# A change to a kernel

A Trainium2 kernel in raw Bass. Each change is traced through the code before it is run; then its result is given, and at the end why.

## The inputs

The reference program's inputs, by name, type and shape:

~~~text
x: float32 [16, 112, 256]
ctx_1024: float32 [16, 375, 256]
mask_1x1xSxS2_ik0: int32 [1, 1, 112, 375]
L0_attn_Wq: float32 [256, 256]
L0_attn_bq: float32 [256]
L0_attn_Wk: float32 [256, 256]
L0_attn_bk: float32 [256]
L0_attn_Wv: float32 [256, 256]
L0_attn_bv: float32 [256]
L0_attn_Wo: float32 [256, 256]
L0_attn_bo: float32 [256]
L0_attn_W_cross: float32 [16, 16, 16]
L0_attn_shift_weights: float32 [16, 8]
L0_attn_gate: float32 [16]
L0_xattn_w_q: float32 [256, 256]
L0_xattn_w_k: float32 [256, 256]
L0_xattn_w_v: float32 [256, 256]
L0_xattn_w_o: float32 [256, 256]
L0_ffn_w_gate: float32 [704, 256]
L0_ffn_w_up: float32 [704, 256]
L0_ffn_w_down: float32 [256, 704]
~~~

## The kernel

This version passes the check below. Parts that the changes do not touch are left out, as marked.

~~~python
from contextlib import ExitStack
import concourse.bass as bass
from concourse import mybir
F32 = mybir.dt.float32
BF16 = mybir.dt.bfloat16
F16 = mybir.dt.float16
I32 = mybir.dt.int32
U32 = mybir.dt.uint32
ALU = mybir.AluOpType
ACT = mybir.ActivationFunctionType
AX = mybir.AxisListType
P = 128
B, S, D = 16, 112, 256
SC = 375
H, HD = 16, 16
PAIRS = H // 2
GROUPS, GH = 4, 4
KC = 3
CK = SC // KC
DT = D // P
VW = 32
MS = 8
I = 704
IH = I // 2
IC = 6
ILAST = I - (IC - 1) * P
GU = 2 * I // P
BLK = 16
NEG = -1.0e30
EPS = 1e-5
SCALE = float(HD) ** -0.5
TIE = 1.0 + 2.0 ** -22
ROUND = 0.75 * 2.0 ** 23
FIRST_FULL, LAST_FULL = 5, 12
ITERS = (LAST_FULL - FIRST_FULL + 1) // 2
SCORE_ORDER = ["A0", "A1", "A2", "A3", "X0", "X1", "X2", "X3", "X4", "X5", "X6", "X7", "X8", "X9", "X10", "X11",
               "X12", "X13", "X14", "X15"]
PROB_ORDER = ["X0.0", "X0.1", "X0.2", "X1.0", "X1.1", "X1.2", "A0", "X2.0", "A1", "X2.1", "A2", "X2.2", "A3",
              "X3.0", "X3.1", "X3.2"]
MISC_ORDER = ["hT0", "hT1", "q", "down", "A.mT", "k", "X.xT", "v", "gate0", "up0", "gate1", "up1", "A.out",
              "A.att", "K0", "A.o", "X.out", "V0", "X.att", "K1", "A.xT", "V1", "X.mT", "X.o", "A.q", "V2"]
STAGES = {"front": 2, "selfa": 1, "context": 1, "cross": 0, "crosspv": -1, "ctail": -1, "ffn": -2, "ftail": -3}
STAGE_OF = {label: stage for stage, labels in (
    ("front", "q k v"), ("context", "K0 K1 V0 V1 V2"), ("ctail", "X.out X.att X.o"),
    ("ffn", "X.xT gate0 up0 gate1 up1"), ("ftail", "hT0 hT1 down")) for label in labels.split()}
QUANT_AFTER = {-2: [0, 1]}
QUANT_WITHIN = {-1: [2, 3], 0: [4, 5], 1: [6, 7]}
TURN_AFTER = {-1: ["gu0", "gu1", "gu2"], 0: ["gu3", "gu4"], 1: ["gu5"], 2: ["dn0", "dn1", "dn2"]}
PREP = {"prep": ["wq", "bq"], **{f"after{i}": labels for i, labels in TURN_AFTER.items()}}
def stage_of(label):
    if label in STAGE_OF:
        return STAGE_OF[label]
    if label[0] == "A":
        return "selfa"
    return "crosspv" if label[1].isdigit() and "." in label else "cross"
class Batch:
    def __init__(self, k, c):
        self.k, self.c = k, c
    def times(self, per, plus=0):
        n = per * self.c + plus
        return n if self.k is None else self.k * (2 * per) + n
    def round(self, per, plus=0):
        n = per * (self.c // 2) + plus
        return n if self.k is None else self.k * per + n
    def __add__(self, n):
        return Batch(self.k, self.c + n)
    @property
    def par(self):
        return self.c % 2
def stages(i):
    return {name: i + d for name, d in STAGES.items() if i.k is not None or 0 <= (i + d).c < B}
PHASES = ["prep"]
for _i in range(-2, B + 3):
    PHASES += [_i, f"after{_i}"]
class Ring:
    def __init__(self, order, full, taken, prep=False):
        self.order, self.full, self.taken = order, full, taken
        self.first, n = {}, 0
        self.labels = {}
        for ph in PHASES:
            if isinstance(ph, str):
                labels = PREP.get(ph, []) if prep else []
            else:
                live = stages(Batch(None, ph))
                labels = [x for x in order if stage_of(x) in live]
            self.first[ph], self.labels[ph] = n, labels
            n += len(labels)
    def at(self, slot, label):
        if isinstance(slot, str):
            n = self.first[slot] + self.labels[slot].index(label)
            return n % 2, n // 2
        n = self.first[slot.c] + self.labels[slot.c].index(label)
        if slot.k is None:
            return n % 2, n // 2
        return n % 2, slot.k * len(self.order) + n // 2
    def wait_free(self, eng, slot, label, after=()):
        bank, _ = self.at(slot, label)
        need = {}
        for x, more in [(label, 0)] + [(x, 1) for x in after]:
            p, before = self.at(slot, x)
            static = self.at(Batch(None, slot.c) if isinstance(slot, Batch) else slot, x)[1] + more
            if p not in need or static > need[p][0]:
                need[p] = (static, before + more)
        for p, (static, count) in need.items():
            if static > 0:
                eng.wait_ge(self.taken[p], count)
        return bank
    def wait_full(self, eng, slot, label):
        bank, before = self.at(slot, label)
        eng.wait_ge(self.full[bank], before + 1)
        return bank
    def wait_taken(self, eng, slot, label):
        bank, before = self.at(slot, label)
        eng.wait_ge(self.taken[bank], before + 1)
class Chain:
    def __init__(self, sem, per):
        self.sem, self.per, self.n = sem, per, 0
    def done(self, ins):
        ins.then_inc(self.sem, 1)
        self.n += 1
    def wait(self, eng, batch):
        eng.wait_ge(self.sem, batch.times(self.per, self.n))
    def end(self):
        assert self.n == self.per, (self.sem, self.n, self.per)
        self.n = 0
def decoder_layer(nc, x, xT, ctxT, mask, wq, wkT, wvT, woT, bq, bk, bv, bo, wc, shift, gate,
                  xwqT, xwkT, xwvT, xwoT, wgu, wd, out):
    with ExitStack() as ctx:
        def sb(name, shape, dt=F32):
            return ctx.enter_context(nc.sbuf_tensor(name, shape, dt))
        def sem(name):
            return ctx.enter_context(nc.semaphore(name))
# ... lines 133 to 142 left out
        move_a = sb("move_a", [P, H, S], BF16)
        mT = sb("mT", [H, 2, S])
        half = sb("half", [S, 1])
        wq_n = sb("wq_n", [P, DT, D])
# ... lines 147 to 158 left out
        bo_s = sb("bo_s", [S, D])
        wc_s = sb("wc_s", [P, DT, HD])
        shift_s = sb("shift_s", [P, DT, MS])
        gate_s = sb("gate_s", [P, DT])
        row_i = sb("row_i", [P, 1], I32)
        rowf_i = sb("rowf_i", [P, 3], I32)
        rowf = sb("rowf", [P, 3])
        lag_i = sb("lag_i", [P, HD, MS], I32)
        lag = sb("lag", [P, HD, MS])
        head_i = sb("head_i", [P, P // HD], I32)
        headsel = sb("headsel", [P, P // HD])
        odd = sb("odd", [P, 2])
        mix = sb("mix", [P, DT, HD])
        mixt = sb("mixt", [P, HD, MS])
        sig = sb("sig", [P, DT])
        sige = sb("sige", [P, DT])
        blockdiag = sb("blockdiag", [P, DT, P // HD, HD])
        wgu_n = sb("wgu_n", [P, GU, D])
        wd_n = sb("wd_n", [P, DT, I])
# ... lines 178 to 190 left out
        xk_parts = sb("xk_parts", [P, 2, 2, DT, SC], F16)
        aQ = sb("aQ", [P, 2, PAIRS, 2, S], F16)
        aK = sb("aK", [P, 2, PAIRS, S], F16)
        xQ = sb("xQ", [P, 2, PAIRS, 2, S], F16)
        xK = sb("xK", [P, 2, PAIRS, SC], F16)
        aV = sb("aV", [S, 2, H, VW])
        xV = sb("xV", [CK, 2, KC, H, VW])
# ... lines 198 to 204 left out
        rsum = sb("rsum", [S, 2, H])
        att = sb("att", [S, 2, H, HD])
        aattT = sb("aattT", [P, DT, S])
        xattT = sb("xattT", [P, DT, S])
# ... lines 209 to 225 left out
        NB = max(2 * D, I) // BLK
# ... lines 227 to 233 left out
        def scratch(name, width):
            return nc.dram_tensor(name, (2, 2, DT, 4, 2 * HD, width), F16, kind="Internal").ap()
        aq_dram, ak_dram = scratch("aq_dram", 2 * S), scratch("ak_dram", S)
        xq_dram, xk_dram = scratch("xq_dram", 2 * S), scratch("xk_dram", SC)
        def bank(name):
            return ctx.enter_context(nc.psum_tensor(name, [P, 512], F32))
# ... lines 240 to 243 left out
        def pair(name):
            return [sem(f"{name}0"), sem(f"{name}1")]
        scores = Ring(SCORE_ORDER, pair("score_full"), pair("score_taken"))
        probs = Ring(PROB_ORDER, pair("prob_full"), pair("prob_taken"))
        miscs = Ring(MISC_ORDER, pair("misc_full"), pair("misc_taken"), prep=True)
        w_mix, w_qk, w_x, w_gu, w_dn, w_mask = (sem(n) for n in ("w_mix", "w_qk", "w_x", "w_gu", "w_dn", "w_mask"))
        xT_in, x_in, ctx_in = pair("xT_in"), pair("x_in"), pair("ctx_in")
        aq_out, ak_out, xq_out, xk_out = sem("aq_out"), sem("ak_out"), sem("xq_out"), sem("xk_out")
        aq_in, ak_in, xq_in, xk_in = pair("aq_in"), pair("ak_in"), pair("xq_in"), pair("xk_in")
        y_out = pair("y_out")
        consts = sem("consts")
# ... lines 255 to 277 left out
        def run(eng, prep, after, slot):
            prep()
            for i in range(-2, FIRST_FULL):
                slot(Batch(None, i))
                after(i)
            with eng.Fori(0, ITERS) as k:
                slot(Batch(k, FIRST_FULL))
                slot(Batch(k, FIRST_FULL + 1))
            for i in range(LAST_FULL + 1, B + 3):
                slot(Batch(None, i))
        def wait_if(eng, s, value):
            if not (isinstance(value, int) and value <= 0):
                eng.wait_ge(s, value)
        @block.sync
        def _(sp):
            def prep():
                for t in range(DT):
                    heads = slice(t * (P // HD), (t + 1) * (P // HD))
                    sp.dma_start(shift_s[:, t, :], shift[heads, :].unsqueeze(1).to_broadcast([P // HD, HD, MS])).then_inc(w_mix, 16)
                    sp.dma_start(gate_s[:, t:t + 1], gate[heads, :].unsqueeze(1).to_broadcast([P // HD, HD, 1])).then_inc(w_mix, 16)
                sp.dma_start(wc_s[:], wc.rearrange("(t p) g -> p t g", p=P)).then_inc(w_mix, 16)
                sp.dma_start(wq_n[:], wq.rearrange("(t p) d -> p t d", p=P)).then_inc(w_mix, 16)
                sp.dma_start(bq_n[:], bq).then_inc(w_mix, 16)
                load_xT(Batch(None, 0))
                sp.dma_start(wkT_s[:], wkT.rearrange("(t p) d -> p t d", p=P)).then_inc(w_qk, 16)
                sp.dma_start(bk_s[:], bk).then_inc(w_qk, 16)
                sp.dma_start(wvT_s[:], wvT.rearrange("(t p) d -> p t d", p=P)).then_inc(w_qk, 16)
                sp.dma_start(bv_s[:], bv.partition_broadcast(S)).then_inc(w_qk, 16)
                sp.dma_start(bo_s[:], bo.partition_broadcast(S)).then_inc(w_qk, 16)
                sp.dma_start(mask_i, mask).then_inc(w_mask, 16)
                sp.dma_start(mask_t_i[H:P, :], mask).then_inc(w_mask, 16)
                load_x(Batch(None, 0))
                sp.dma_start(wgu_n[:], wgu.rearrange("(t p) d -> p t d", p=P)).then_inc(w_gu, 16)
            def after(i):
                if i != -2:
                    return
                load_xT(Batch(None, 1))
                load_ctx(Batch(None, 0))
                for dst, src in ((woT_s, woT), (xwqT_s, xwqT), (xwkT_s, xwkT), (xwvT_s, xwvT)):
                    sp.dma_start(dst[:], src.rearrange("(t p) d -> p t d", p=P)).then_inc(w_x, 16)
                sp.dma_start(wd_n[:], wd.rearrange("(t p) d -> p t d", p=P)).then_inc(w_dn, 16)
                sp.dma_start(xwoT_s[:], xwoT.rearrange("(t p) d -> p t d", p=P)).then_inc(w_x, 16)
            def load_xT(b):
                sp.dma_start(xT_s[:, b.par], xT.rearrange("(t p) s -> p t s", p=P)[:, :, bass.ds(b.times(S), S)]).then_inc(xT_in[b.par], 16)
            def load_x(b):
                sp.dma_start(x_s[:, b.par], x[bass.ds(b.times(S), S), :]).then_inc(x_in[b.par], 16)
            def load_ctx(b):
                sp.dma_start(ctxT_s[:, b.par], ctxT.rearrange("(t p) s -> p t s", p=P)[:, :, bass.ds(b.times(SC), SC)]).then_inc(ctx_in[b.par], 16)
            def put(b, parts, dram, out_sem, in_sem, key):
                wait_if(sp, in_sem[b.par], b.round(64))
                sp.nop(nofuse=True)
                src = parts[:, b.par].rearrange("p r t s -> p (r t) s" if key else "p r t a s -> p (r t) (a s)")
                sp.dma_start(dram[b.par].rearrange("r t j d s -> (j d) (r t) s"), src).then_inc(out_sem, 16)
            def get(b, dram, packed, out_sem, in_sem, used, key):
                sp.wait_ge(out_sem, b.times(16, 16))
                sp.nop(nofuse=True)
                wait_if(sp, used, b.times(GROUPS, -GROUPS))
                sp.nop(nofuse=True)
                for r in range(4):
                    part = r % 2 if key else r // 2
                    src = dram[b.par, part].rearrange("t j d s -> d (t j) s")
                    dst = packed[32 * r:32 * r + 32, b.par]
                    dst = dst if key else dst.rearrange("p j a s -> p j (a s)")
                    sp.dma_start(dst, src).then_inc(in_sem[b.par], 16)
            def slot(i):
                live = stages(i)
                if (i.k is not None or 0 <= (i + 3).c < B) and (i.k is not None or i.c >= -1):
                    b = i + 3
                    miscs.wait_full(sp, i + -1, "v")
                    sp.nop(nofuse=True)
                    load_xT(b)
                if i.k is not None or 1 <= (i + 2).c < B:
                    b = i + 2
                    wait_if(sp, xres_ready, b.times(1, -1))
                    sp.nop(nofuse=True)
                    load_x(b)
                    if i.k is not None or i.c >= 0:
                        miscs.wait_full(sp, i + -1, "V2")
                        sp.nop(nofuse=True)
                    load_ctx(b)
                if "front" in live:
                    b = live["front"]
                    sp.wait_ge(ak_lo, b.times(1, 1))
                    sp.nop(nofuse=True)
                    put(b, ak_parts, ak_dram, ak_out, ak_in, True)
                    sp.wait_ge(aq_lo, b.times(2, 2))
                    sp.nop(nofuse=True)
                    put(b, aq_parts, aq_dram, aq_out, aq_in, False)
                    get(b, ak_dram, aK, ak_out, ak_in, apv_done, True)
                    get(b, aq_dram, aQ, aq_out, aq_in, apv_done, False)
                if "ftail" in live:
                    b = live["ftail"]
                    sp.wait_ge(x_ready[2], b.times(1, 1))
                    sp.nop(nofuse=True)
                    sp.dma_start(out[bass.ds(b.times(S), S), :], y[:, b.par]).then_inc(y_out[b.par], 16)
                if "context" in live:
                    sp.wait_ge(xk_lo, live["context"].times(2, 2))
                    sp.nop(nofuse=True)
                    put(live["context"], xk_parts, xk_dram, xk_out, xk_in, True)
                    get(live["context"], xk_dram, xK, xk_out, xk_in, xpv_done, True)
                if "selfa" in live:
                    sp.wait_ge(xq_lo, live["selfa"].times(2, 2))
                    sp.nop(nofuse=True)
                    put(live["selfa"], xq_parts, xq_dram, xq_out, xq_in, False)
                    get(live["selfa"], xq_dram, xQ, xq_out, xq_in, xpv_done, False)
            run(sp, prep, after, slot)
            for s in y_out:
# ... lines 385 to 388 left out
        def _(pool):
            def prep():
                pool.iota(row_i[:], pattern=[[0, 1]], base=0, channel_multiplier=1).then_inc(rows, 1)
                pool.iota(lag_i[:], pattern=[[1, HD], [-1, MS]], base=0, channel_multiplier=0).then_inc(rows, 1)
                pool.iota(head_i[:], pattern=[[1, P // HD]], base=0, channel_multiplier=0).then_inc(rows, 1)
                for tile in (ident, identb, causal4, shift_a, move_x, move_a, negeye):
                    pool.memset(tile[:], 0.0).then_inc(consts, 1)
# ... lines 396 to 416 left out
            def residual(b):
                pool.wait_ge(x_in[b.par], b.round(16, 16))
                wait_if(pool, x_ready[0], b.times(1, -1))
                pool.tensor_tensor(xres[:, b.par], x_s[:, b.par], bo_s[:], ALU.add).then_inc(xres_ready, 1)
            def keep_x1(b):
                pool.wait_ge(x_ready[0], b.times(1, 1))
                wait_if(pool, x_ready[1], b.times(1, -1))
                pool.nop(nofuse=True)
                pool.tensor_copy(x1kept[:, b.par], x1[:, b.par]).then_inc(kept, 1)
            def diagonal(i, b, g, cross):
                if g == 0:
                    miscs.wait_taken(pool, i, "X.mT" if cross else "A.mT")
                n, dst, done = (1, move_x, xdiag_ready) if cross else (0, move_a, adiag_ready)
                heads = slice(GH * g, GH * g + GH)
                pool.tensor_tensor(dst[0:H, heads, :], mT[:, n].unsqueeze(1).to_broadcast([H, GH, S]),
                                   negeye[:, heads].unsqueeze(2).to_broadcast([H, GH, S]), ALU.mult).then_inc(done, 1)
            def power(n, b):
                pool.wait_ge(var_ready[n], b.times(1, 1))
                pool.tensor_tensor(rstd[:, n], veps[:, n], half[:], ALU.pow).then_inc(rstd_ready[n], 1)
            def slot(i):
                live = stages(i)
                fr, a, kv, c, p, ct, f, ft = (live.get(n) for n in STAGES)
                if c:
                    keep_x1(c)
                if a:
                    residual(a)
                    for g in range(GROUPS):
                        diagonal(i, a, g, False)
                if ft:
                    power(2, ft)
                if a:
                    power(0, a)
                if ct:
                    power(1, ct)
                if c:
                    diagonal(i, c, 0, True)
                    diagonal(i, c, 1, True)
                    diagonal(i, c, 2, True)
                    diagonal(i, c, 3, True)
            run(pool, prep, lambda i: None, slot)
        @block.scalar
        def _(act):
            def copy(dst, src, **kw):
                return act.activation(dst, src, ACT.Identity, **kw)
            def prep():
                act.wait_ge(w_mix, 16 * 7)
                act.activation(sige[:], gate_s[:], ACT.Exp, scale=-1.0).then_inc(gate_exp, 1)
                m = miscs.wait_full(act, "prep", "wq")
                copy(wqT_s[:], misc[m][:].rearrange("p (t o) -> p t o", t=DT)).then_inc(miscs.taken[m], 1)
                act.wait_ge(w_qk, 16 * 5)
                act.wait_ge(consts, 19)
                act.wait_ge(odd_ready, 1)
            def turned_weights(i):
                for label in TURN_AFTER.get(i, ()):
# ... lines 471 to 478 left out
                    if f < 2:
                        copy(wdT[:, 2 * f:2 * f + 2, :], v).then_inc(miscs.taken[m], 1)
                    else:
                        copy(wdT[:, 4, :], v[:, 0, :])
                        copy(wdT[0:ILAST, 5, :], v[0:ILAST, 1, :]).then_inc(miscs.taken[m], 1)
            def exp_self(i, b, g):
                m = probs.wait_full(act, i, f"A{g}")
                wait_if(act, apv_done, b.times(GROUPS, g - 1))
                act.activation(aP[:, g % 2], prob[m][0:S, 0:GH * S].rearrange("p (h q) -> p h q", h=GH),
                               ACT.Exp).then_inc(probs.taken[m], 1)
            def exp_cross(i, b, g, c):
                if c == 0:
                    wait_if(act, xpv_done, b.times(GROUPS, g - 1))
                m = probs.wait_full(act, i, f"X{g}.{c}")
                act.activation(xP[:, g % 2, c], prob[m][0:CK, 0:GH * S].rearrange("p (h q) -> p h q", h=GH),
                               ACT.Exp).then_inc(probs.taken[m], 1)
            def q_hi(i, b):
                miscs.wait_taken(act, i, "q")
                wait_if(act, aq_out, b.times(16, -16))
                for a in range(2):
                    copy(aq_parts[:, b.par, 0, :, a, :], qf[:, b.par], scale=odd[:, a:a + 1]).then_inc(aq_hi, 1)
            def k_hi(i, b):
                miscs.wait_taken(act, i, "k")
                wait_if(act, ak_out, b.times(16, -16))
                copy(ak_parts[:, b.par, 0], kf[:]).then_inc(ak_hi, 1)
            def ctxk_hi(i, b, t):
                m = miscs.wait_full(act, i, f"K{t}")
                wait_if(act, xk_lo, b.times(2, t - 1))
                copy(kcf[:, t], misc[m][:, 0:SC]).then_inc(miscs.taken[m], 1)
                miscs.wait_taken(act, i, f"K{t}")
                if t == 0:
                    wait_if(act, xk_out, b.times(16, -16))
                copy(xk_parts[:, b.par, 0, t], kcf[:, t]).then_inc(xk_hi, 1)
            def ctxv(i, b, c):
                m = miscs.wait_full(act, i, f"V{c}")
                wait_if(act, xpv_done, b.times(GROUPS, -GROUPS))
                copy(xV[:, b.par, c, :, 0:HD], misc[m][0:CK, 0:D].rearrange("p (h d) -> p h d", h=H)).then_inc(miscs.taken[m], 1)
            def xq_hi_(i, b):
                m = miscs.wait_full(act, i, "A.q")
                wait_if(act, xq_lo, b.times(2, 0))
                copy(qcf[:], misc[m][:, 0:DT * S].rearrange("p (t s) -> p t s", t=DT), scale=SCALE).then_inc(miscs.taken[m], 1)
                miscs.wait_taken(act, i, "A.q")
                wait_if(act, xq_out, b.times(16, -16))
                for a in range(2):
                    copy(xq_parts[:, b.par, 0, :, a, :], qcf[:], scale=odd[:, a:a + 1]).then_inc(xq_hi, 1)
            def maxima(i, n, label):
                m = miscs.wait_full(act, i, label)
                copy(mT[:, n], misc[m][0:H, 0:S]).then_inc(miscs.taken[m], 1)
            def pv_out(b, pv, pv_done, dst, ready):
                act.wait_ge(pv_done, b.times(GROUPS, GROUPS))
                copy(dst[:, b.par], pv[:, 0:GROUPS * S].rearrange("p (g q) -> p g q", g=GROUPS)).then_inc(ready, 1)
            def take(i, label, dst, n=DT):
                m = miscs.wait_full(act, i, label)
                copy(dst, misc[m][:, 0:n * S].rearrange("p (t s) -> p t s", t=n)).then_inc(miscs.taken[m], 1)
            def tanh(i, b, u):
                m = miscs.wait_full(act, i, f"gate{u}")
                act.activation(th[:, u], misc[m][0:S, 0:IH], ACT.Tanh, scale=0.5).then_inc(tanh_ready, 1)
            def hT1(i, b):
                m = miscs.wait_full(act, i, "hT1")
                copy(hqT[:, 4], misc[m][:, 0:S])
                copy(hqT[0:ILAST, 5], misc[m][0:ILAST, S:2 * S]).then_inc(miscs.taken[m], 1)
# ... lines 540 to 612 left out
        def _(dve):
            def scale_blocks(v, dst, factor, n, nb, done, wait, last):
                a, s, t, r = (z[0:n, 0:nb] for z in (qamax, qscale, qties, qinv))
                done(dve.tensor_reduce(a, v.rearrange("p (n k) -> p n k", k=BLK), AX.X, ALU.max,
                                       apply_absolute_value=True))
                wait()
                done(dve.tensor_scalar(s, a, factor / 6.0, 1e-12, ALU.mult, ALU.max))
                wait()
                done(dve.tensor_scalar(t, s, TIE / factor, None, ALU.mult))
                wait()
                done(dve.reciprocal(r, t))
            def divide_blocks(v, dst, factor, n, nb, done, wait, last):
                t1, t2 = qt1[0:n, 0:nb * BLK], qt2[0:n, 0:nb * BLK]
                wait()
                done(dve.tensor_tensor(t1.rearrange("p (n k) -> p n k", k=BLK), v.rearrange("p (n k) -> p n k", k=BLK),
                                       qinv[0:n, 0:nb].unsqueeze(2).to_broadcast([n, nb, BLK]), ALU.mult))
                wait()
                done(dve.tensor_scalar(t2.bitcast(U32), t1.bitcast(U32), 0x7F800000, None, ALU.bitwise_and))
                wait()
                done(dve.tensor_scalar(t2, t2, 1.0, ROUND, ALU.max, ALU.mult))
            def round_blocks(v, dst, factor, n, nb, done, wait, last):
                t1, t2 = qt1[0:n, 0:nb * BLK], qt2[0:n, 0:nb * BLK]
                wait()
                done(dve.tensor_tensor(t1, t1, t2, ALU.add))
                wait()
                done(dve.tensor_tensor(t1, t1, t2, ALU.subtract))
                wait()
                last(dve.tensor_tensor(dst.rearrange("p (n k) -> p n k", k=BLK), t1.rearrange("p (n k) -> p n k", k=BLK),
                                       qscale[0:n, 0:nb].unsqueeze(2).to_broadcast([n, nb, BLK]), ALU.mult))
            count = [0]
            def step(ins):
                count[0] += 1
                ins.then_inc(prep_c, 1)
                dve.wait_ge(prep_c, count[0])
            def prep():
# ... lines 648 to 665 left out
                for t in range(DT):
# ... lines 667 to 669 left out
                    dve.tensor_tensor(blockdiag[:, t], mix[:, t].unsqueeze(1).to_broadcast([P, P // HD, HD]),
                                      headsel[:].unsqueeze(2).to_broadcast([P, P // HD, HD]),
                                      ALU.mult).then_inc(diag_ready, 1)
                m = miscs.wait_full(dve, "prep", "bq")
# ... lines 674 to 677 left out
            def after(i):
                if i == -2:
                    masks()
                for f in QUANT_AFTER.get(i, ()):
                    for part in (scale_blocks, divide_blocks, round_blocks):
                        quant_part(f, part)
            def masks():
                dve.wait_ge(w_mask, 32)
                step(dve.tensor_scalar(maskbias[:], mask_i, 0, NEG, ALU.is_equal, ALU.mult))
                step(dve.tensor_scalar(shift_x[:], mask_t_i, 0, NEG, ALU.is_equal, ALU.mult))
                step(dve.memset(shift_x[0:H], 1.0))
                step(dve.tensor_scalar(junk[:, 0], mask_i, 0, None, ALU.not_equal))
                step(dve.tensor_reduce(alive[:], junk[:, 0], AX.X, ALU.max))
                dve.tensor_scalar(alive_eye[:], ident[0:S, 0:S], alive[:, 0:1], None, ALU.mult).then_inc(mask_ready, 1)
            def quant_part(f, part):
                if f < 6:
                    n = min(2, GU - 2 * f)
                    v, nb = wgu_n[:, 2 * f:2 * f + n].rearrange("p t d -> p (t d)"), n * D // BLK
                else:
                    v, nb = wd_n[:, f - 6], I // BLK
                if part is scale_blocks:
                    dve.wait_ge(w_gu if f < 6 else w_dn, 16)
                part(v, v, 1.0, P, nb, step, lambda: None, lambda ins: ins.then_inc(wfq, 1))
                if part is round_blocks:
                    dve.wait_ge(wfq, f + 1)
            def quant_within(i, place):
                if i.k is None and i.c in QUANT_WITHIN:
                    quant_part(QUANT_WITHIN[i.c][place // 3], (scale_blocks, divide_blocks, round_blocks)[place % 3])
            def max_self(i, b, g):
                m = scores.wait_full(dve, i, f"A{g}")
                dve.tensor_reduce(amax[:, b.par, GH * g:GH * g + GH],
                                  score[m][0:S, 0:GH * S].rearrange("p (h k) -> p h k", h=GH),
                                  AX.X, ALU.max).then_inc(scores.taken[m], 1)
            def max_cross(i, b, *heads):
                for h in heads:
                    m = scores.wait_full(dve, i, f"X{h}")
                    dve.nop(nofuse=True)
                    dve.tensor_tensor_reduce(junk[:, m], score[m][0:S, 0:SC], maskbias[:], 1.0, -3.0e38, ALU.add, ALU.max,
                                             xmax[:, b.par, h:h + 1]).then_inc(scores.taken[m], 1)
            def q_lo(i, b, first):
                if first:
                    m = miscs.wait_full(dve, i, "q")
                    dve.tensor_tensor(qf[:, b.par], misc[m][:, 0:DT * S].rearrange("p (t s) -> p t s", t=DT),
                                      bq_s[:].unsqueeze(2).to_broadcast([P, DT, S]), ALU.add).then_inc(miscs.taken[m], 1)
                    return
                for a in range(2):
                    dve.wait_ge(aq_hi, b.times(2, a + 1))
                    dve.scalar_tensor_tensor(out=aq_parts[:, b.par, 1, :, a, :], in0=qf[:, b.par], scalar=odd[:, a:a + 1],
                                             in1=aq_parts[:, b.par, 0, :, a, :], op0=ALU.mult,
                                             op1=ALU.subtract).then_inc(aq_lo, 1)
            def k_lo(i, b, first):
                if first:
                    m = miscs.wait_full(dve, i, "k")
                    dve.tensor_tensor(kf[:], misc[m][:, 0:DT * S].rearrange("p (t s) -> p t s", t=DT),
                                      bk_s[:].unsqueeze(2).to_broadcast([P, DT, S]), ALU.add).then_inc(miscs.taken[m], 1)
                    return
                dve.wait_ge(ak_hi, b.times(1, 1))
                dve.tensor_tensor(ak_parts[:, b.par, 1], kf[:], ak_parts[:, b.par, 0], ALU.subtract).then_inc(ak_lo, 1)
            def v_self(i, b):
                m = miscs.wait_full(dve, i, "v")
                wait_if(dve, apv_done, b.times(GROUPS, -GROUPS))
                dve.tensor_tensor(aV[:, b.par, :, 0:HD], misc[m][0:S, 0:D].rearrange("p (h d) -> p h d", h=H),
                                  bv_s[:].rearrange("p (h d) -> p h d", h=H), ALU.add).then_inc(miscs.taken[m], 1)
            def ctxk_lo(i, b, t):
                dve.wait_ge(xk_hi, b.times(2, t + 1))
                dve.tensor_tensor(xk_parts[:, b.par, 1, t], kcf[:, t], xk_parts[:, b.par, 0, t],
                                  ALU.subtract).then_inc(xk_lo, 1)
            def xq_lo_(i, b):
                for a in range(2):
                    dve.wait_ge(xq_hi, b.times(2, a + 1))
                    dve.scalar_tensor_tensor(out=xq_parts[:, b.par, 1, :, a, :], in0=qcf[:], scalar=odd[:, a:a + 1],
                                             in1=xq_parts[:, b.par, 0, :, a, :], op0=ALU.mult,
                                             op1=ALU.subtract).then_inc(xq_lo, 1)
            def normalise(i, b, n, label):
                m = miscs.wait_full(dve, i, label)
                v = misc[m][0:S].rearrange("p (h d) -> p h d", h=H)
                c_norm[n].done(dve.reciprocal(rsum[:, n], v[:, :, HD]))
                c_norm[n].wait(dve, b)
                dve.tensor_tensor(att[:, n], v[:, :, 0:HD], rsum[:, n].unsqueeze(2).to_broadcast([S, H, HD]),
                                  ALU.mult).then_inc(miscs.taken[m], 1)
                c_norm[n].end()
            def moments(i, b, n, label, add):
# ... lines 760 to 768 left out
                dve.tensor_scalar(veps[:, n], mv[:, n, 1:2], EPS, None, ALU.add).then_inc(var_ready[n], 1)
            def layernorm(b, n, dst):
                dve.wait_ge(rstd_ready[n], b.times(1, 1))
                dve.tensor_scalar(dst, res[:, n], mv[:, n, 0:1], rstd[:, n], ALU.subtract,
                                  ALU.mult).then_inc(x_ready[n], 1)
            def quant_x(b, part):
                c = c_quant[0]
                if part is scale_blocks:
                    dve.wait_ge(x_ready[1], b.times(1, 1))
                part(x2[:, b.par], xq[:], 1.0, S, D // BLK, c.done, lambda: c.wait(dve, b),
                     lambda ins: ins.then_inc(xq_ready, 1))
                if part is round_blocks:
                    c.end()
            def quant_h(b, u, part):
                c, half_ = c_quant[1 + u], slice(u * IH, (u + 1) * IH)
                part(hb[:, half_], hq[:, half_], 0.5, S, IH // BLK, c.done, lambda: c.wait(dve, b),
                     lambda ins: ins.then_inc(hq_ready, 1))
                if part is round_blocks:
                    c.end()
            def gate_(i, b, u):
                m = miscs.wait_full(dve, i, f"gate{u}")
                dve.wait_ge(tanh_ready, b.times(2, u + 1))
                dve.scalar_tensor_tensor(out=gat[:, u], in0=th[:, u], scalar=1.0, in1=misc[m][0:S, 0:IH], op0=ALU.add,
                                         op1=ALU.mult).then_inc(miscs.taken[m], 1)
            def up(i, b, u):
                miscs.wait_taken(dve, i, f"gate{u}")
                m = miscs.wait_full(dve, i, f"up{u}")
                dve.tensor_tensor(hb[:, u * IH:(u + 1) * IH], gat[:, u], misc[m][0:S, 0:IH],
                                  ALU.mult).then_inc(miscs.taken[m], 1)
                miscs.wait_taken(dve, i, f"up{u}")
            def slot(i):
                live = stages(i)
                fr, a, kv, c, p, ct, f, ft = (live.get(n) for n in STAGES)
                if a:
                    max_self(i, a, 0)
                    max_self(i, a, 1)
                if f:
                    quant_x(f, scale_blocks)
                if a:
                    max_self(i, a, 2)
                if f:
                    quant_x(f, divide_blocks)
                if a:
                    max_self(i, a, 3)
                if fr:
                    q_lo(i, fr, True)
                if f:
                    quant_x(f, round_blocks)
                if ft:
                    moments(i, ft, 2, "down", x2[:, ft.par])
                if fr:
                    k_lo(i, fr, True)
                    q_lo(i, fr, False)
                    k_lo(i, fr, False)
                    v_self(i, fr)
                quant_within(i, 0)
                quant_within(i, 1)
                quant_within(i, 2)
                if c:
                    max_cross(i, c, 0)
                    max_cross(i, c, 1)
                    max_cross(i, c, 2)
                    max_cross(i, c, 3)
                if ft:
                    wait_if(dve, y_out[ft.par], ft.round(16))
                    layernorm(ft, 2, y[:, ft.par])
                if f:
                    gate_(i, f, 0)
                    up(i, f, 0)
                if c:
                    max_cross(i, c, 4)
                    max_cross(i, c, 5)
                if f:
                    quant_h(f, 0, scale_blocks)
                    gate_(i, f, 1)
                if c:
                    max_cross(i, c, 6)
                    max_cross(i, c, 7)
                if f:
                    quant_h(f, 0, divide_blocks)
                    up(i, f, 1)
                if c:
                    max_cross(i, c, 8)
                    max_cross(i, c, 9)
                if a:
                    normalise(i, a, 0, "A.out")
                if c:
                    max_cross(i, c, 10)
                    max_cross(i, c, 11)
                if f:
                    quant_h(f, 0, round_blocks)
                if c:
                    max_cross(i, c, 12)
                    max_cross(i, c, 13)
                quant_within(i, 3)
                if a:
                    dve.wait_ge(xres_ready, a.times(1, 1))
                    moments(i, a, 0, "A.o", xres[:, a.par])
                if ct:
                    normalise(i, ct, 1, "X.out")
                if c:
                    max_cross(i, c, 14)
                if a:
                    wait_if(dve, kept, a.times(1, -1))
                    layernorm(a, 0, x1[:, a.par])
                quant_within(i, 4)
                if c:
                    max_cross(i, c, 15)
                if f:
                    quant_h(f, 1, scale_blocks)
                if kv:
                    ctxk_lo(i, kv, 0)
                if f:
                    quant_h(f, 1, divide_blocks)
                if kv:
                    ctxk_lo(i, kv, 1)
                if f:
                    quant_h(f, 1, round_blocks)
                if ct:
                    dve.wait_ge(kept, ct.times(1, 1))
                    moments(i, ct, 1, "X.o", x1kept[:, ct.par])
                if a:
                    xq_lo_(i, a)
                quant_within(i, 5)
                if ct:
                    layernorm(ct, 1, x2[:, ct.par])
            run(dve, prep, after, slot)
        @block.tensor
        def _(pe):
            def prep():
# ... lines 899 to 912 left out
                pe.wait_ge(w_qk, 16 * 5)
            def turn_weights(i):
                if i == -2:
                    pe.wait_ge(consts, 19)
                    pe.wait_ge(mask_ready, 1)
                for label in TURN_AFTER.get(i, ()):
                    f = int(label[2:])
                    m = miscs.wait_free(pe, f"after{i}", label)
                    if label[0] == "g":
                        pe.wait_ge(wfq, f + 1)
                        for t in range(DT):
                            for n in range(min(2, GU - 2 * f)):
                                mm = pe.transpose(misc[m][:, t * D + n * P:t * D + (n + 1) * P],
                                                  wgu_n[:, 2 * f + n, t * P:(t + 1) * P], ident[:])
                        mm.then_inc(miscs.full[m], 1)
                        continue
                    pe.wait_ge(wfq, 8)
                    for c in range(2):
                        k = P if 2 * f + c < IC - 1 else ILAST
                        for t in range(DT):
                            mm = pe.transpose(misc[m][0:k, c * D + t * P:c * D + (t + 1) * P],
                                              wd_n[:, t, (2 * f + c) * P:(2 * f + c) * P + k], ident[:])
                    mm.then_inc(miscs.full[m], 1)
                for label in TURN_AFTER.get(i, ())[-2:]:
                    miscs.wait_taken(pe, f"after{i}", label)
            def scores_self(i, b, g):
                if g == 0:
                    pe.wait_ge(aq_in[b.par], b.round(64, 64))
                    pe.wait_ge(ak_in[b.par], b.round(64, 64))
                m = scores.wait_free(pe, i, f"A{g}")
                pe.matmul(score[m][0:S, 0:GH * S], identb[:], causal4[:].rearrange("p h k -> p (h k)"),
                          start=True, stop=False)
                for h in range(GH):
                    j, a = (GH * g + h) // 2, h % 2
                    mm = pe.matmul(score[m][0:S, h * S:(h + 1) * S], aQ[:, b.par, j, a, :], aK[:, b.par, j, :],
                                   start=False, stop=(h == GH - 1))
                mm.then_inc(scores.full[m], 1)
            def scores_cross(i, b, *heads):
                for h in heads:
                    if h == 0:
                        pe.wait_ge(xq_in[b.par], b.round(64, 64))
                        pe.wait_ge(xk_in[b.par], b.round(64, 64))
                    m = scores.wait_free(pe, i, f"X{h}")
                    pe.matmul(score[m][0:S, 0:SC], xQ[:, b.par, h // 2, h % 2, :], xK[:, b.par, h // 2, :],
                              start=True, stop=True).then_inc(scores.full[m], 1)
            def turned(i, b, label, g, K, Q, keys, shift_, move, ready):
                m = probs.wait_free(pe, i, label)
                o = prob[m][0:keys.stop - keys.start, 0:GH * S]
                for j in (2 * g, 2 * g + 1):
                    pe.matmul(o[:, (j % 2) * 2 * S:(j % 2 + 1) * 2 * S], K[:, b.par, j, keys],
                              Q[:, b.par, j].rearrange("p a q -> p (a q)"), start=(j % 2 == 0), stop=False)
                pe.wait_ge(ready, b.times(GROUPS, g + 1))
                pe.matmul(o, shift_[:, keys], move[:, GH * g:GH * g + GH].rearrange("p h q -> p (h q)"),
                          start=False, stop=True).then_inc(probs.full[m], 1)
            def turned_self(i, b, g):
                turned(i, b, f"A{g}", g, aK, aQ, slice(0, S), shift_a, move_a, adiag_ready)
            def turned_cross(i, b, g, c):
                turned(i, b, f"X{g}.{c}", g, xK, xQ, slice(c * CK, (c + 1) * CK), shift_x, move_x, xdiag_ready)
            def turn_max(i, b, label, mx):
                m = miscs.wait_free(pe, i, label)
                scores.wait_taken(pe, i, "A2" if label == "A.mT" else "X14")
                pe.nop(nofuse=True)
                scores.wait_taken(pe, i, "A3" if label == "A.mT" else "X15")
                pe.transpose(misc[m][0:H, 0:S], mx[:, b.par], ident[0:S, 0:S]).then_inc(miscs.full[m], 1)
            def pv_self(i, b, g):
                if g == 0:
                    wait_if(pe, aoT_ready, b.times(1, 0))
                probs.wait_taken(pe, i, f"A{g}")
                for h in range(GH):
                    mm = pe.matmul(apv[VW * h:VW * h + VW, g * S:(g + 1) * S], aV[:, b.par, GH * g + h, :],
                                   aP[:, g % 2, h, :], start=True, stop=True)
                mm.then_inc(apv_done, 1)
            def pv_cross(i, b, g, c):
                if g == 0 and c == 0:
                    wait_if(pe, xoT_ready, b.times(1, 0))
                probs.wait_taken(pe, i, f"X{g}.{c}")
                for h in range(GH):
                    mm = pe.matmul(xpv[VW * h:VW * h + VW, g * S:(g + 1) * S], xV[:, b.par, c, GH * g + h, :],
                                   xP[:, g % 2, c, h, :], start=(c == 0), stop=(c == KC - 1))
                if c == KC - 1:
                    mm.then_inc(xpv_done, 1)
            def project(i, label, weightT, actT, n, after=()):
                m = miscs.wait_free(pe, i, label, after)
                for t in range(DT):
                    for c in range(DT):
                        mm = pe.matmul(misc[m][:, t * n:(t + 1) * n], weightT[:, c, t * P:(t + 1) * P], actT[:, c, :],
                                       start=(c == 0), stop=(c == DT - 1))
                mm.then_inc(miscs.full[m], 1)
            def project_rows(i, label, actT, weightT, rows_, cols, after=()):
                m = miscs.wait_free(pe, i, label, after)
                for c in range(DT):
                    mm = pe.matmul(misc[m][0:rows_, 0:cols], actT(c), weightT(c), start=(c == 0), stop=(c == DT - 1))
                mm.then_inc(miscs.full[m], 1)
            def front(i, b, label):
                if label == "q":
                    pe.wait_ge(xT_in[b.par], b.round(16, 16))
                    project(i, "q", wqT_s, xT_s[:, b.par], S)
                elif label == "k":
                    project(i, "k", wkT_s, xT_s[:, b.par], S)
                else:
                    project_rows(i, "v", lambda c: xT_s[:, b.par, c], lambda c: wvT_s[:, c], S, D)
            def ctx_k(i, b, t):
                if t == 0:
                    pe.wait_ge(ctx_in[b.par], b.round(16, 16))
                m = miscs.wait_free(pe, i, f"K{t}")
                for c in range(DT):
                    mm = pe.matmul(misc[m][:, 0:SC], xwkT_s[:, c, t * P:(t + 1) * P], ctxT_s[:, b.par, c, :],
                                   start=(c == 0), stop=(c == DT - 1))
                mm.then_inc(miscs.full[m], 1)
            def ctx_v(i, b, n):
                project_rows(i, f"V{n}", lambda c: ctxT_s[:, b.par, c, n * CK:(n + 1) * CK], lambda c: xwvT_s[:, c], CK, D)
            def turn_out(i, b, label, src, ready):
                m = miscs.wait_free(pe, i, label)
                pe.wait_ge(ready, b.times(1, 1))
                for g in range(GROUPS):
                    mm = pe.transpose(misc[m][0:S, g * P:(g + 1) * P], src[:, b.par, g, :], ident[:])
                mm.then_inc(miscs.full[m], 1)
            def turn(i, label, src, chunks, free, after=()):
                m = miscs.wait_free(pe, i, label, after)
                for n, c in enumerate(chunks):
                    k = min(P, free - c * P)
                    mm = pe.transpose(misc[m][0:k, n * S:(n + 1) * S], src[:, c * P:c * P + k], ident[0:S, 0:S])
                mm.then_inc(miscs.full[m], 1)
            def turn_alive(i, b):
                pe.wait_ge(x_ready[0], b.times(1, 1))
                m = miscs.wait_free(pe, i, "A.xT")
                for t in range(DT):
                    mm = pe.matmul(misc[m][:, t * S:(t + 1) * S], x1[:, b.par, t * P:(t + 1) * P], alive_eye[:],
                                   start=True, stop=True)
                mm.then_inc(miscs.full[m], 1)
            def gate_up(i, b, what, u):
                lo = (I if what == "up" else 0) + u * IH
                project_rows(i, f"{what}{u}", lambda c: xqT[:, c], lambda c: wguT[:, c, lo:lo + IH], S, IH)
            def down(i, b):
                m = miscs.wait_free(pe, i, "down", after=("hT0", "hT1"))
                for c in range(IC):
                    k = P if c < IC - 1 else ILAST
                    mm = pe.matmul(misc[m][0:S, 0:D], hqT[0:k, c, :], wdT[0:k, c, :], start=(c == 0), stop=(c == IC - 1))
                mm.then_inc(miscs.full[m], 1)
            def slot(i):
                live = stages(i)
                fr, a, kv, c, p, ct, f, ft = (live.get(n) for n in STAGES)
                if a:
                    scores_self(i, a, 0)
                    scores_self(i, a, 1)
                if ft:
                    pe.wait_ge(hq_ready, ft.times(2, 2))
                    turn(i, "hT0", hq[:], range(4), I)
                if p:
                    turned_cross(i, p, 0, 0)
                if ft:
                    turn(i, "hT1", hq[:], range(4, IC), I)
                if a:
                    scores_self(i, a, 2)
                if p:
                    turned_cross(i, p, 0, 1)
                if a:
                    scores_self(i, a, 3)
                if fr:
                    front(i, fr, "q")
                if p:
                    turned_cross(i, p, 0, 2)
                    pv_cross(i, p, 0, 0)
                if ft:
                    down(i, ft)
                if p:
                    turned_cross(i, p, 1, 0)
                    pv_cross(i, p, 0, 1)
                if a:
                    turn_max(i, a, "A.mT", amax)
                if fr:
                    front(i, fr, "k")
                if p:
                    pv_cross(i, p, 0, 2)
                    turned_cross(i, p, 1, 1)
                    pv_cross(i, p, 1, 0)
                if f:
                    pe.wait_ge(xq_ready, f.times(1, 1))
                    turn(i, "X.xT", xq[:], range(DT), D)
                if fr:
                    front(i, fr, "v")
                if p:
                    turned_cross(i, p, 1, 2)
                    pv_cross(i, p, 1, 1)
                if c:
                    scores_cross(i, c, 0)
                    scores_cross(i, c, 1)
                if a:
                    turned_self(i, a, 0)
                if p:
                    pv_cross(i, p, 1, 2)
                if f:
                    miscs.wait_taken(pe, i, "X.xT")
                    pe.nop(nofuse=True)
                    gate_up(i, f, "gate", 0)
                if p:
                    turned_cross(i, p, 2, 0)
                if a:
                    pv_self(i, a, 0)
                if c:
                    scores_cross(i, c, 2)
                    scores_cross(i, c, 3)
                if a:
                    turned_self(i, a, 1)
                if p:
                    pv_cross(i, p, 2, 0)
                if f:
                    gate_up(i, f, "up", 0)
# ... lines 1121 to 1157 left out
                if p:
                    pv_cross(i, p, 3, 0)
                if c:
                    scores_cross(i, c, 10)
                    scores_cross(i, c, 11)
                if p:
                    turned_cross(i, p, 3, 2)
                    pv_cross(i, p, 3, 1)
                if a:
                    turn(i, "A.att", att[:, 0].rearrange("p h d -> p (h d)"), range(DT), D, after=("A.out",))
                if c:
                    scores_cross(i, c, 12)
                    scores_cross(i, c, 13)
                if p:
                    pv_cross(i, p, 3, 2)
                if kv:
                    if i.k is None and kv.c == 0:
                        pe.wait_ge(w_x, 16 * 5)
                    ctx_k(i, kv, 0)
                if a:
                    project_rows(i, "A.o", lambda c: aattT[:, c], lambda c: woT_s[:, c], S, D, after=("A.att",))
                if c:
                    scores_cross(i, c, 14)
                if ct:
                    turn_out(i, ct, "X.out", xoT, xoT_ready)
                if c:
                    scores_cross(i, c, 15)
                if kv:
                    ctx_v(i, kv, 0)
                if ct:
                    turn(i, "X.att", att[:, 1].rearrange("p h d -> p (h d)"), range(DT), D, after=("X.out",))
                if kv:
                    ctx_k(i, kv, 1)
                if a:
                    turn_alive(i, a)
                if kv:
                    ctx_v(i, kv, 1)
                if c:
                    turn_max(i, c, "X.mT", xmax)
                if ct:
                    project_rows(i, "X.o", lambda c: xattT[:, c], lambda c: xwoT_s[:, c], S, D, after=("X.att",))
                if a:
                    project(i, "A.q", xwqT_s, x1T, S, after=("A.xT",))
                if kv:
                    ctx_v(i, kv, 2)
            run(pe, prep, turn_weights, slot)
INS = ["x", "xT", "ctxT", "mask", "wq", "wkT", "wvT", "woT", "bq", "bk", "bv", "bo", "wc", "shift", "gate",
       "xwqT", "xwkT", "xwvT", "xwoT", "wgu", "wd"]
def kernel(**inputs):
    import numpy as np
    import concourse.bacc as bacc
    from concourse.bass_utils import run_bass_kernel_spmd
    a = {n: np.asarray(v) for n, v in inputs.items()}
    laid = {
        "x": a["x"].reshape(B * S, D),
        "xT": a["x"].reshape(B * S, D).T,
        "ctxT": a["ctx_1024"].reshape(B * SC, D).T,
        "mask": a["mask_1x1xSxS2_ik0"].reshape(S, SC),
        "wq": a["L0_attn_Wq"], "wkT": a["L0_attn_Wk"].T, "wvT": a["L0_attn_Wv"].T, "woT": a["L0_attn_Wo"].T,
        "bq": a["L0_attn_bq"].reshape(DT, P).T, "bk": a["L0_attn_bk"].reshape(DT, P).T, "bv": a["L0_attn_bv"], "bo": a["L0_attn_bo"],
        "wc": a["L0_attn_W_cross"].reshape(H * HD, HD), "shift": a["L0_attn_shift_weights"],
        "gate": a["L0_attn_gate"].reshape(H, 1),
        "xwqT": a["L0_xattn_w_q"].T, "xwkT": a["L0_xattn_w_k"].T, "xwvT": a["L0_xattn_w_v"].T,
# ... lines 1221 to 1225 left out
    for n in INS:
        v = np.ascontiguousarray(laid[n])
        arrays[f"in_{n}"] = v
        aps.append(nc.dram_tensor(f"in_{n}", v.shape, mybir.dt.from_np(v.dtype), kind="ExternalInput").ap())
    out = nc.dram_tensor("out", (B * S, D), F32, kind="ExternalOutput").ap()
# ... lines 1231 to 1234 left out
~~~

## The check

Each version is built for the chip and then run in the instruction-level simulator with its race detector on. The run must end, and the outputs must be finite and agree with the reference within bounds. A version can fail by a data race, a semaphore race, a deadlock, NaN or inf, wrong values, a read of memory that it has not written, or a refusal by the build. The simulator fills memory that was never written with NaN and refuses most reads of bytes that still belong to an earlier tile.

## Change 1, to the kernel above

~~~diff
--- before.py
+++ after.py
@@ -324,7 +324,7 @@
             def load_ctx(b):
                 sp.dma_start(ctxT_s[:, b.par], ctxT.rearrange("(t p) s -> p t s", p=P)[:, :, bass.ds(b.times(SC), SC)]).then_inc(ctx_in[b.par], 16)
             def put(b, parts, dram, out_sem, in_sem, key):
-                wait_if(sp, in_sem[b.par], b.round(64))
+                wait_if(sp, in_sem[b.par], b.round(32))
                 sp.nop(nofuse=True)
                 src = parts[:, b.par].rearrange("p r t s -> p (r t) s" if key else "p r t a s -> p (r t) (a s)")
                 sp.dma_start(dram[b.par].rearrange("r t j d s -> (j d) (r t) s"), src).then_inc(out_sem, 16)
@@ -333,12 +333,14 @@
                 sp.nop(nofuse=True)
                 wait_if(sp, used, b.times(GROUPS, -GROUPS))
                 sp.nop(nofuse=True)
-                for r in range(4):
-                    part = r % 2 if key else r // 2
-                    src = dram[b.par, part].rearrange("t j d s -> d (t j) s")
-                    dst = packed[32 * r:32 * r + 32, b.par]
+                for u in range(2):
+                    if key:
+                        src = dram[b.par].rearrange("r t j d s -> r d (t j) s")
+                    else:
+                        src = dram[b.par, u].rearrange("t j d s -> d (t j) s").unsqueeze(0).to_broadcast([2, 2 * HD, PAIRS, 2 * S])
+                    dst = packed[64 * u:64 * u + 64, b.par]
                     dst = dst if key else dst.rearrange("p j a s -> p j (a s)")
-                    sp.dma_start(dst, src).then_inc(in_sem[b.par], 16)
+                    sp.dma_start(dst.rearrange("(r d) j s -> r d j s", r=2), src).then_inc(in_sem[b.par], 16)
             def slot(i):
                 live = stages(i)
                 if (i.k is not None or 0 <= (i + 3).c < B) and (i.k is not None or i.c >= -1):
@@ -937,8 +939,8 @@
                     miscs.wait_taken(pe, f"after{i}", label)
             def scores_self(i, b, g):
                 if g == 0:
-                    pe.wait_ge(aq_in[b.par], b.round(64, 64))
-                    pe.wait_ge(ak_in[b.par], b.round(64, 64))
+                    pe.wait_ge(aq_in[b.par], b.round(32, 32))
+                    pe.wait_ge(ak_in[b.par], b.round(32, 32))
                 m = scores.wait_free(pe, i, f"A{g}")
                 pe.matmul(score[m][0:S, 0:GH * S], identb[:], causal4[:].rearrange("p h k -> p (h k)"),
                           start=True, stop=False)
@@ -950,8 +952,8 @@
             def scores_cross(i, b, *heads):
                 for h in heads:
                     if h == 0:
-                        pe.wait_ge(xq_in[b.par], b.round(64, 64))
-                        pe.wait_ge(xk_in[b.par], b.round(64, 64))
+                        pe.wait_ge(xq_in[b.par], b.round(32, 32))
+                        pe.wait_ge(xk_in[b.par], b.round(32, 32))
                     m = scores.wait_free(pe, i, f"X{h}")
                     pe.matmul(score[m][0:S, 0:SC], xQ[:, b.par, h // 2, h % 2, :], xK[:, b.par, h // 2, :],
                               start=True, stop=True).then_inc(scores.full[m], 1)
~~~

### Trace

1. Hunks in order.
 - `put`: `b.round(64)` becomes `b.round(32)` on `in_sem[b.par]`; this reaches aq_in, ak_in, xq_in, xk_in.
 - `get`: four DMAs of 32 partitions become two of 64. Both sides are written with four dims, `r d j s`. Destinations are aK, aQ, xK, xQ; sources are the matching DRAM scratch tensors.
 - `scores_self`: waits on aq_in and ak_in change from `round(64, 64)` to `round(32, 32)`.
 - `scores_cross`: the same change for xq_in and xk_in.

2. Semaphore totals. Each `get` now runs `for u in range(2)` with `then_inc(in_sem[b.par], 16)`, so a batch adds 32 to its parity's semaphore.
 - Batch 0: `round(32, 32)` is 32*0+32 = 32. Batch 1 uses the other semaphore and also needs 32. Batch 2 needs 64. Batch 15 needs 32*7+32 = 256.
 - In the loop with k=1 and c=5, `round` gives k*32 + 32*2 + 32 = 128. The batch is 2*1+5 = 7, the fourth odd one, and 4*32 = 128. The counts agree.

3. Does `put` of batch b wait for the last reader of its DRAM half? `round(32)` is 0 for batches 0 and 1, where `wait_if` skips it. For batch 2 it is 32, which is both loads of batch 0 complete. For batch 14 it is 224 = 7*32. Overwriting `dram[b.par]` is ordered after the reads.

4. Could two DMAs in flight on one semaphore let a wait pass early? The Trainium skill warns of this when intermediate values are used. Here the wait is at the sum of both DMAs.
 - The next batch of the same parity cannot start loading until its `put` has seen the old total and `out_sem` has advanced.
 - Intermediate values are never waited on, so this closes with `wait_if(sp, in_sem[b.par], b.round(32))`.

5. Are the packed tiles free? `wait_if(sp, used, b.times(GROUPS, -GROUPS))` still stands before both loads. For batch 2 it needs 4 of apv_done or xpv_done, which is batch 0 complete. The PE's reads of K and Q in `turned_*` precede that batch's last PV matmul in the PE program. PE matmuls complete in order by the Trainium skill. No new overwrite arises.

6. Logical contents of K. The old loop set blocks r=0..3 to parts 0,1,0,1. The new source `"r t j d s -> r d (t j) s"` gives part r to the 32 partitions at 64u+32r, again 0,1,0,1. `(t j)` is 2*4 = 8 = PAIRS. The source shape is [2, 32, 8, S] for aK and [2, 32, 8, 375] for xK; the destinations have the same shape.

7. Logical contents of Q. The old parts were 0,0,1,1 through `r // 2`. The new source `dram[b.par, u]` with a leading stride of 0 and count 2 puts part u into both blocks of 64u. `to_broadcast([2, 2 * HD, PAIRS, 2 * S])` is [2, 32, 8, 224]; the destination after `(a s)` and `(r d)` is [2, 32, 8, 224]. A source may repeat. All 128 partitions are covered, so no unwritten bytes remain if the intended addresses are hit.

8. Is the operand legal as a DMA operand? For aK the source is:
 - width 112; d step 112; j step 32*112 = 3584; t step 4*3584 = 14336; r step 2*14336 = 28672.
 - (t j) merges into a step of 3584 with count 8. The rest is [28672,2], [112,32], [3584,8], [1,112].
 - r and d do not merge, because 32*112 = 3584 is not 28672. d and j do not merge, and j and s do not merge. Four dims remain.
 - For xK with width 375 the list is [96000,2], [375,32], [12000,8], [1,375], also four.
 - For Q it is [0,2], [224,32], [7168,8], [1,224], also four.

9. What did the printed DMAs ask of the builder before? `put` folds its sides to `(j d) (r t) s`, three dims. The old `get` used `d (t j) s`, three dims. The weight loads use `p t d`. The `shift` load is made once per `t`, leaving three dims with its broadcast; one load over both t would need four. So no printed DMA shows a pattern with four irreducible dims. The new `get` is the first to ask for one. The Trainium skill does not say how many dims the builder's DMA accepts, so the printed lines suggest a limit without proving it.

10. The SBUF side. `dst.rearrange("(r d) j s -> r d j s", r=2)` has leading dim r, which steps 32 partitions, and second dim d, which steps one partition. The Trainium skill's DMA rules warn that an SBUF-side pattern whose non-leading dim steps whole partitions builds, but takes the partition from dim 0 only and applies later steps inside that partition's row.
 - Read that way, partitions 64u and 64u+32 alone would be reached, with steps running past their rows.
 - The destination's j and s can merge to one run. The source's r and d cannot merge.

11. Does that lead to a build refusal or to wrong data? If four dims are accepted and addressed flat, steps 6 and 7 give the right contents. If they are addressed by the DGE rule, most of aK, aQ, xK and xQ stays unwritten and the first `scores_self` reads it. If the builder limits the pattern, the refusal comes before any run. The printed lines do not settle which addressing the simulator uses.

12. Left-out places: parts of prep, moments, slot and turned_weights are not printed. The changed semaphores have their score waits in printed lines, so nothing is inferred from the gaps.

13. Weighing. Semaphore arithmetic, reuse ordering and logical contents all close. The one open fault is the DMA in `get`: a four-dim pattern on both sides, irreducible at the source, with the SBUF partitions split over two dims. A refusal at build time would be met first and on every schedule; that no earlier printed DMA has more than three dims, the per-`t` split of `shift` included, leans that way. Flat acceptance would give a pass, closed by `round(32, 32)`, and remains a real possibility. The forecast is a refusal by the build at the first `dma_start` in `get`.

Verdict before the run: the build refuses it (chance of passing: 36 in 100).

### Result

The version was refused by the build.

~~~text
AssertionError: Cannot rearrange SBTensorHandle or PSumTensorHandle across different partitions
  line 385, in _: run(sp, prep, after, slot)
  line 281, in run: slot(Batch(None, i))
  line 368, in slot: get(b, ak_dram, aK, ak_out, ak_in, apv_done, True)
  line 343, in get: sp.dma_start(dst.rearrange("(r d) j s -> r d j s", r=2), src).then_inc(in_sem[b.par], 16)
~~~

## Trying a fix

The message names an on-chip tensor rearranged across partitions. Its line 343 is the new `dst.rearrange("(r d) j s -> r d j s", r=2)` for `aK`: partitions 64u to 64u+63 are split into two dims, which the builder forbids before any DMA is formed. Step 10 saw the split but took it to build; step 9's dim limit was not reached. The destination must keep one partition dim. Merely dropping the split leaves four irreducible source dims. The `shift` load shows an unsplit 128-partition destination against a three-dim source. Scratch laid out `r d j t s` gives K `(r d)` by one run and Q a broadcast, `d` and one run. `put` then needs one DMA per r, its totals 32, and PE pair indices follow the `(j t)` order.

~~~diff
--- before.py
+++ after.py
@@ -233,5 +233,5 @@
         qinv = sb("qinv", [P, NB])
         def scratch(name, width):
-            return nc.dram_tensor(name, (2, 2, DT, 4, 2 * HD, width), F16, kind="Internal").ap()
+            return nc.dram_tensor(name, (2, 2, 2 * HD, 4, DT, width), F16, kind="Internal").ap()
         aq_dram, ak_dram = scratch("aq_dram", 2 * S), scratch("ak_dram", S)
         xq_dram, xk_dram = scratch("xq_dram", 2 * S), scratch("xk_dram", SC)
@@ -327,8 +327,9 @@
                 wait_if(sp, in_sem[b.par], b.round(32))
                 sp.nop(nofuse=True)
-                src = parts[:, b.par].rearrange("p r t s -> p (r t) s" if key else "p r t a s -> p (r t) (a s)")
-                sp.dma_start(dram[b.par].rearrange("r t j d s -> (j d) (r t) s"), src).then_inc(out_sem, 16)
+                for r in range(2):
+                    src = parts[:, b.par, r].rearrange("p t s -> p (t s)" if key else "p t a s -> p (t a s)")
+                    sp.dma_start(dram[b.par, r].rearrange("d j t s -> j d (t s)"), src).then_inc(out_sem, 16)
             def get(b, dram, packed, out_sem, in_sem, used, key):
-                sp.wait_ge(out_sem, b.times(16, 16))
+                sp.wait_ge(out_sem, b.times(32, 32))
                 sp.nop(nofuse=True)
                 wait_if(sp, used, b.times(GROUPS, -GROUPS))
@@ -336,10 +337,10 @@
                 for u in range(2):
                     if key:
-                        src = dram[b.par].rearrange("r t j d s -> r d (t j) s")
+                        src = dram[b.par].rearrange("r d j t s -> (r d) (j t s)")
                     else:
-                        src = dram[b.par, u].rearrange("t j d s -> d (t j) s").unsqueeze(0).to_broadcast([2, 2 * HD, PAIRS, 2 * S])
+                        src = dram[b.par, u].rearrange("d j t s -> d (j t s)").unsqueeze(0).to_broadcast([2, 2 * HD, PAIRS * 2 * S])
                     dst = packed[64 * u:64 * u + 64, b.par]
-                    dst = dst if key else dst.rearrange("p j a s -> p j (a s)")
-                    sp.dma_start(dst.rearrange("(r d) j s -> r d j s", r=2), src).then_inc(in_sem[b.par], 16)
+                    dst = dst.rearrange("p j s -> p (j s)" if key else "p j a s -> p (j a s)")
+                    sp.dma_start(dst, src).then_inc(in_sem[b.par], 16)
             def slot(i):
                 live = stages(i)
@@ -497,10 +498,10 @@
             def q_hi(i, b):
                 miscs.wait_taken(act, i, "q")
-                wait_if(act, aq_out, b.times(16, -16))
+                wait_if(act, aq_out, b.times(32, -32))
                 for a in range(2):
                     copy(aq_parts[:, b.par, 0, :, a, :], qf[:, b.par], scale=odd[:, a:a + 1]).then_inc(aq_hi, 1)
             def k_hi(i, b):
                 miscs.wait_taken(act, i, "k")
-                wait_if(act, ak_out, b.times(16, -16))
+                wait_if(act, ak_out, b.times(32, -32))
                 copy(ak_parts[:, b.par, 0], kf[:]).then_inc(ak_hi, 1)
             def ctxk_hi(i, b, t):
@@ -510,5 +511,5 @@
                 miscs.wait_taken(act, i, f"K{t}")
                 if t == 0:
-                    wait_if(act, xk_out, b.times(16, -16))
+                    wait_if(act, xk_out, b.times(32, -32))
                 copy(xk_parts[:, b.par, 0, t], kcf[:, t]).then_inc(xk_hi, 1)
             def ctxv(i, b, c):
@@ -521,5 +522,5 @@
                 copy(qcf[:], misc[m][:, 0:DT * S].rearrange("p (t s) -> p t s", t=DT), scale=SCALE).then_inc(miscs.taken[m], 1)
                 miscs.wait_taken(act, i, "A.q")
-                wait_if(act, xq_out, b.times(16, -16))
+                wait_if(act, xq_out, b.times(32, -32))
                 for a in range(2):
                     copy(xq_parts[:, b.par, 0, :, a, :], qcf[:], scale=odd[:, a:a + 1]).then_inc(xq_hi, 1)
@@ -938,4 +939,6 @@
                 for label in TURN_AFTER.get(i, ())[-2:]:
                     miscs.wait_taken(pe, f"after{i}", label)
+            def place(j):
+                return (j % 4) * 2 + j // 4
             def scores_self(i, b, g):
                 if g == 0:
@@ -947,5 +950,5 @@
                 for h in range(GH):
                     j, a = (GH * g + h) // 2, h % 2
-                    mm = pe.matmul(score[m][0:S, h * S:(h + 1) * S], aQ[:, b.par, j, a, :], aK[:, b.par, j, :],
+                    mm = pe.matmul(score[m][0:S, h * S:(h + 1) * S], aQ[:, b.par, place(j), a, :], aK[:, b.par, place(j), :],
                                    start=False, stop=(h == GH - 1))
                 mm.then_inc(scores.full[m], 1)
@@ -956,5 +959,5 @@
                         pe.wait_ge(xk_in[b.par], b.round(32, 32))
                     m = scores.wait_free(pe, i, f"X{h}")
-                    pe.matmul(score[m][0:S, 0:SC], xQ[:, b.par, h // 2, h % 2, :], xK[:, b.par, h // 2, :],
+                    pe.matmul(score[m][0:S, 0:SC], xQ[:, b.par, place(h // 2), h % 2, :], xK[:, b.par, place(h // 2), :],
                               start=True, stop=True).then_inc(scores.full[m], 1)
             def turned(i, b, label, g, K, Q, keys, shift_, move, ready):
@@ -962,6 +965,6 @@
                 o = prob[m][0:keys.stop - keys.start, 0:GH * S]
                 for j in (2 * g, 2 * g + 1):
-                    pe.matmul(o[:, (j % 2) * 2 * S:(j % 2 + 1) * 2 * S], K[:, b.par, j, keys],
-                              Q[:, b.par, j].rearrange("p a q -> p (a q)"), start=(j % 2 == 0), stop=False)
+                    pe.matmul(o[:, (j % 2) * 2 * S:(j % 2 + 1) * 2 * S], K[:, b.par, place(j), keys],
+                              Q[:, b.par, place(j)].rearrange("p a q -> p (a q)"), start=(j % 2 == 0), stop=False)
                 pe.wait_ge(ready, b.times(GROUPS, g + 1))
                 pe.matmul(o, shift_[:, keys], move[:, GH * g:GH * g + GH].rearrange("p h q -> p (h q)"),
~~~

No SBUF partition dim is split any more, and every DMA side has at most three dims. Each `get` still issues two loads and adds 32. `put` adds 32 to `out_sem`, matched in `get` and all four scalar waits. Old pair 4t+j sits at 2j+t, which `place` supplies at every printed reader. Remaining risks are the builder's matching of unsplit SBUF rows with `j d` or broadcast dims, and a hidden use of the old layout or counts; a pass is likelier than not. Chance of passing: 76 in 100.

The patched version passed the check.

The pass confirms that the builder takes unsplit 64- and 128-partition SBUF rows against split or broadcast DRAM dims, in simulation, not on a chip. The patch cures the fault for the check and keeps two loads per `get`, but gives up the single store in `put`, so a batch makes four DMAs per tensor where the change had three. Dropping only the SBUF split was not tried, so the new scratch layout, the doubled `out_sem` counts and `place` are not proven necessary.

## Why change 1 failed

The deciding rule is the builder's: a rearrange of an on-chip tensor that is an `SBTensorHandle` or `PSumTensorHandle`, as here in raw Bass, has to leave its partition dim whole. It comes from the message. Before the change each destination was a plain slice of 32 partitions, and its remaining rearrange, `"p j a s -> p j (a s)"`, kept p. The Trainium skill's DMA page says such an SBUF-side pattern builds and mis-addresses; this builder refuses the view earlier.

On a chip. The build refuses this version, so no program exists and nothing reaches a chip.

The trace in hindsight. The forecast was right, but its leading cause was only partly the real one. Step 13 rested the refusal mainly on "a four-dim pattern on both sides, irreducible at the source"; the split that step 10 had quoted came second there. Step 10's "builds" does not hold for this builder, and step 11 weighed a refusal only as a limit on the pattern, not as a rule against splitting the partitions. Step 9's dim limit was a guess from the shape of earlier DMAs. It stays open, because the changed `dma_start` in `get` was never entered and the patched version keeps its `put` and `get` DMAs to three dims or fewer. Step 11's question of flat or DGE addressing falls away for the failing version. The waits 32, 64, 128 and 256 and the source steps 28672, 96000 and 7168 hold; the waits stand in the patched version too. Step 5 leans partly on `pv_self` and `turned_self` calls in left-out lines of `slot`, so step 12's "nothing is inferred from the gaps" holds for the score waits only.

To carry over. When a change in raw Bass rearranges an SBUF or PSUM tensor (an `SBTensorHandle` or `PSumTensorHandle`), as the source or the destination of a DMA or elsewhere, check that the pattern leaves dim 0, the partitions, whole, because this builder refuses a split such as `"(r d) j s -> r d j s"` of such a handle before the DMA is made.
